# A change to a kernel

A Trainium2 kernel in raw Bass. Each change is traced through the code before it is run; then its result is given, and at the end why.

## The inputs

From the reference program:

~~~python
kernel_name = 'mk_gnn_resnorm_d1_gnn_r32_7b1ed2'
~~~

The reference program's inputs, by name, type and shape:

~~~text
x: float32 [50000, 160]
src: int32 [50000]
dst: int32 [50000]
edge_attr_16: float32 [50000, 16]
edge_attr_4: float32 [50000, 4]
node_vec1: float32 [50000, 1]
L0_gnn_Wfc1: float32 [16, 64]
L0_gnn_Wfc2: float32 [64, 192]
L0_gnn_Wsc0: float32 [64, 64]
L0_gnn_Wsc1: float32 [32, 32]
L0_gnn_Wl1_0: float32 [64, 64]
L0_gnn_Wl1_1: float32 [32, 32]
L0_gnn_Wl2_s: float32 [96, 64]
L0_gnn_Wl2_v: float32 [96, 32]
L0_gnn_Wa: float32 [96, 1]
~~~

## The kernel

This version passes the check below. Parts that the changes do not touch are left out, as marked.

~~~python
from contextlib import ExitStack
import concourse.bass as bass
from concourse import mybir
P = 128
F32 = mybir.dt.float32
I32 = mybir.dt.int32
ALU = mybir.AluOpType
ACT = mybir.ActivationFunctionType
AX_X = mybir.AxisListType.X
MUL0, MUL1 = 64, 32
VEC = 3 * MUL1
D = MUL0 + VEC
FC_IN, FC_H = 16, 64
HID = MUL0 + MUL1
BLOCK = 8
PAIRS = BLOCK // 2
QUAD = 4
GAT_RING = 4
SHA_RING = 6
AHEAD = 2
CONSTANTS = 20
STARTS = 44
GROUP = 4
RING = 4
X_RING = 6
PART = 6
LAST_GROUPS = 4
EPS = 1e-5
XW = 1 + D
G_TURNED = MUL1
G_SPREAD = MUL1 + XW
G_Q = 0, G_SPREAD + MUL0 + 1
G_X1 = G_Q[0] + MUL1, G_Q[1] + MUL1
G_A = G_X1[0] + VEC, G_SPREAD + MUL0
G_X0 = G_A[0] + 1
GW = 2 * (G_X1[1] - G_X1[0])
GATE, CNT, LABEL = 0, 1 + D, 2 + D
SW = 2 + D
AW = 3 + D
RCNT, GRA = SW, SW + 1
HALF = 64
WP = 60
WC_ROWS = 3
WINDOW = WC_ROWS * WP
Y_A = MUL1
Y_C = Y_A + 1 + D
YW = Y_C + 1 + MUL0
W_H = 0
W_W = W_H + 2 * P
W_E0 = W_W + 2 * P
W_E1 = W_E0 + P
W_YA = W_E1 + P
W_Y1 = W_YA + MUL1 + 1 + MUL0
W_SA = W_Y1 + VEC + 1 + MUL0
W_SB = W_SA + P
WC = W_SB + P
LAST = D - P
def gnn_kernel(nc, turned, spread, x_g, src_t, dst_t, dst_rows, sh_t, ea_t, weights, out):
    NP = turned.shape[0]
    T = src_t.shape[1]
    NB = T // BLOCK
    NQ = T // 2
    NS = T // QUAD
    NG = NP // (P * GROUP)
    NT = NP // P
    EP = T * P
    BASE = EP + WINDOW
    ROWS = NP + P
    EARLY = -(-RING * GROUP * WINDOW // (BLOCK * P))
    FILL = max(f for f in range(1, 9) if ROWS // P % f == 0)
    CH = 4
    assert NB > STARTS // 2 + X_RING + 2 and NG // RING > 2 and NG % 2 == 0 and T <= 512 and NT < CH * P
    inv8, inv32 = MUL0 ** -0.5, MUL1 ** -0.5
    inv96 = HID ** -0.5
    inv_fc = FC_H ** -0.5
    rows = nc.dram_tensor("rows", [BASE + ROWS, AW], F32, kind="Internal").ap()
    starts_dram = nc.dram_tensor("starts_dram", [CH * P], F32, kind="Internal").ap()
    with ExitStack() as ctx:
        def sb(name, shape, dt=F32):
            return ctx.enter_context(nc.sbuf_tensor(name, shape, dt))
        def sem(name):
            return ctx.enter_context(nc.semaphore(name))
        ps = ctx.enter_context(nc.psum_tensor("ps", [P, 8, 512], F32))
        wt = sb("wt", [P, WC])
        wy = sb("wy", [P, WC - W_YA])
        ident = sb("ident", [P, P])
        later_mask = sb("later_mask", [P, P])
# ... lines 88 to 102 left out
        wrong = sb("wrong", [P, 1])
# ... lines 104 to 128 left out
        qprod = sb("qprod", [P, QUAD, 3, MUL1])
        t_sb = sb("t_sb", [P, 2, 3, 2, P])
        h_sb = sb("h_sb", [P, 2, 2, P])
        e_sb = sb("e_sb", [P, 2, 4 * P])
        mid = sb("mid", [P, 2, 2, 2, 2, P])
        z = sb("z", [P, 2, 2, 1 + D])
        msg = sb("msg", [P, BLOCK, AW])
# ... lines 136 to 152 left out
        shift = sb("shift", [P, RING, GROUP])
        def scratch(tile, first, dims, dt=F32):
            flat = tile[:].rearrange("p g k w -> p (g k w)")[:, first:first + dims[0] * dims[1]]
            return flat.bitcast(dt).rearrange("p (a b) -> p a b", b=dims[1])
        below = scratch(fin, 0, (CH, T))
# ... lines 158 to 162 left out
        h_ps = ps[:, 0:2, 3 * P:4 * P]
        e_ps = ps[:, 2:4, :]
        w_ps = ps[:, 4:6, :]
        y_ps = [ps[:, n:n + 2, 0:YW] for n in (2, 6)]
        heads_ps = ps[:, 6:8, YW:YW + T // 2]
        wrong_ps = ps[0:1, 6, YW + T // 2:YW + T // 2 + 1]
        g_ps = ps[:, 7, 0:SW]
        xt_ps = ps[:, 0:2, :].rearrange("p c (k e) -> p (c k) e", e=P)
# ... lines 171 to 193 left out
        wy_ready = sem("wy_ready")
# ... lines 195 to 228 left out
        y_ready = [sem(f"y_ready{t}") for t in range(2)]
# ... lines 230 to 272 left out
        def edge_steps(step, between={}):
            for d in range(NS + 3):
                step(d)
                if d in between:
                    between[d]()
        def alive(d, behind):
            return 0 <= d - behind < NS
        def node_steps(engine, step):
            for g in range(NG + 8):
                step(g // RING, g % RING)
        def group_alive(i, b, behind):
            return not isinstance(i, int) or 0 <= RING * i + b - behind < NG
        def group_has(i, b, behind):
            return not isinstance(i, int) or RING * i + b - behind >= 0
        def groups(i, b, behind=0):
            return RING * i + (b - behind + 1)
        def side(h):
            return slice(h * HALF, h * HALF + WP)
        def block_rows(ap, first):
            return ap[bass.ds(first * P, P), :]
        @block.sync
        def _(sp):
# ... lines 295 to 298 left out
            sp.dma_start(srcs[:, 0:2 * BLOCK], src_t[:, 0:2 * BLOCK]).then_inc(srcs_in, 16)
            sp.dma_start(sh_all[:, first[0]], sh_t[:, first[0]]).then_inc(tables_in, 16)
            sp.dma_start(wt[:, 0:W_YA], weights[:, 0:W_YA]).then_inc(weights_in, 16)
            sp.dma_start(ea_all[:, first[1]], ea_t[:, first[1]]).then_inc(weights_in, 16)
            sp.dma_start(srcs[:, 2 * BLOCK:T], src_t[:, 2 * BLOCK:T]).then_inc(more_srcs_in, 16)
            sp.dma_start(wt[:, W_YA:WC], weights[:, W_YA:WC]).then_inc(more_weights_in, 16)
            sp.dma_start(dsts_i[:], dst_t).then_inc(dsts_in, 16)
            with nc.allow_non_contiguous_dma("one number of each tile of edges, once"):
# ... lines 307 to 312 left out
            def load_features(n):
                part = slice((2 + PART * n) * P, min(2 + PART * (n + 1), NB) * P)
                sp.dma_start(ea_all[:, part], ea_t[:, part]).then_inc(features_in[n], 16)
            sp.wait_ge(gathered[QUAD - 1], 16)
            sp.dma_start(sh_all[:, rest], sh_t[:, rest]).then_inc(sh_rest_in, 16)
            load_features(0)
            def store_messages(i):
                for half in range(2):
                    sp.wait_ge(msg_ready[1], PAIRS * i + (2 * half + 2))
                    sp.dma_start(
                        rows[bass.ds(i * (BLOCK * P) + half * (4 * P), 4 * P), :].rearrange(
                            "(p n) w -> p (n w)", n=4),
                        msg[:, 4 * half:4 * half + 4, :].rearrange("p n w -> p (n w)")
                    ).then_inc(messages_out[half], 16)
            def load_nodes(g):
                n = g % X_RING
                sp.dma_start(xin[:, n].rearrange("p k w -> p (k w)"), block_rows(x_g, g)
                             ).then_inc(x_in[n], 16)
# ... lines 331 to 363 left out
            with sp.If(is_general != 0):
                store_messages(NB - 1)
                for half in range(2):
                    sp.wait_ge(messages_out[half], 16 * NB)
                sp.wait_ge(pads_out, 16)
                sp.wait_ge(zeros_set, 2)
# ... lines 370 to 378 left out
                def load_tile(t):
                    sp.dma_start(g_msg[:], rows[bass.ds(t * P, P), :]).then_inc(g_loaded, 16)
                    sp.dma_start(g_dst[:], dst_rows[bass.ds(t * P, P)].partition_broadcast(P)
                                 ).then_inc(g_loaded, 16)
# ... lines 383 to 389 left out
            with sp.Else():
                for half in range(2):
                    sp.wait_ge(messages_out[half], 16 * EARLY)
                for b in range(RING):
                    load_windows(0, b)
                store_messages(NB - 1)
                for half in range(2):
                    sp.wait_ge(messages_out[half], 16 * NB)
                sp.wait_ge(pads_out, 16)
            def step(i, b):
                if group_alive(i, b, 0):
                    if group_has(i, b, RING):
                        load_windows(i, b)
                    if group_has(i, b, RING) and group_alive(i, b, RING - X_RING):
                        sp.wait_ge(pre_ready, groups(i, b, RING))
                        sp.wait_ge(ra_ready, groups(i, b, RING))
                        load_nodes(RING * (i - 1) + b + X_RING)
                if b % 2 == 1 and group_alive(i, b, 8) and RING * i + b - 8 < NG - LAST_GROUPS:
                    sp.wait_ge(fin_ready, groups(i, b, 8))
                    sp.dma_start(block_rows(out, i * (RING // 2) + (b - 9) // 2),
                                 fin[:, b - 1:b + 1].rearrange("p g k w -> p (g k w)")
                                 ).then_inc(stored[b // 2], 16)
# ... lines 412 to 419 left out
            for g in range(2):
                sp.wait_ge(fin_ready, NG - 2 + g)
                sp.wait_ge(last_fin_ready, 1 + g)
                sp.dma_start(block_rows(out, n)[:, g * half:(g + 1) * half],
                             fin[:, 2 * (n % 2) + g].rearrange("p k w -> p (k w)")
                             ).then_inc(stored[n % 2], 16)
# ... lines 426 to 428 left out
        def _(pool):
# ... lines 430 to 438 left out
            def more_constants():
                for ap, pattern, base, mult in (
                        (column[:], [[1, P]], 0, 0),
                        (tile_base[:], [[GROUP * P, NG], [P, 2]], 0, 0),
# ... lines 443 to 446 left out
                    nc.gpsimd.iota(ap.bitcast(I32), pattern=pattern, base=base,
                                   channel_multiplier=mult).then_inc(iotas_set, 1)
                pool.wait_ge(iotas_set, 6)
                nc.gpsimd.iota(tile_base[side(1), :].bitcast(I32),
# ... lines 451 to 462 left out
            def step(d):
                if not alive(d, 0):
                    return
                if d == 2 * BLOCK // QUAD:
                    pool.wait_ge(more_srcs_in, 16)
                for k in range(2):
                    slot = d % GAT_RING * 2 + k
                    if d >= GAT_RING:
                        pool.wait_ge(t_ready, 2 * (d - GAT_RING) + k + 1)
                    pool.sem_inc(gather_go, 1)
                    for t, of, first in ((0, turned, G_TURNED), (1, spread, G_SPREAD)):
                        tile = QUAD * d + 2 * k + t
                        pool.indirect_dma_start(
                            out=gat[:, slot, first:first + of.shape[1]], out_offset=None, in_=of,
                            in_offset=bass.IndirectOffsetOnAxis(ap=srcs[:, tile:tile + 1], axis=0)
                        ).then_inc(gathered[2 * slot + t], 16)
            def find_windows():
                pool.wait_ge(at_tile_i_ready, 1)
                for c in range(CH):
                    pool.indirect_dma_start(
                        out=picked[:, c, :], out_offset=None,
                        in_=dst_rows.rearrange("(t p) -> t p", p=P),
                        in_offset=bass.IndirectOffsetOnAxis(ap=at_tile_i[:, c:c + 1], axis=0)
                    ).then_inc(picked_in, 16)
            edge_steps(step, {CONSTANTS: more_constants, STARTS - 6: find_windows})
            pool.wait_ge(prepared, 1)
            with pool.If(pool.value_load(general_i[0:1, 0:1], min_val=0, max_val=1) != 0):
                with pool.Fori(0, T) as t:
# ... lines 491 to 493 left out
                    pool.indirect_dma_start(
                        out=rows, out_offset=bass.IndirectOffsetOnAxis(ap=g_row[:, 0:1], axis=0),
                        in_=g_sum[:], in_offset=None, compute_op=ALU.add).then_inc(g_added, 16)
            def step(i, b):
                b0, b3 = b % 2, (b - 3) % 2
                if group_alive(i, b, 0):
                    n = (RING * i + b) % X_RING
                    pool.wait_ge(x_in[n], 16 * ((RING * i + b) // X_RING + 1))
                    if group_has(i, b, 2):
                        pool.wait_ge(xt_ready, groups(i, b, 2))
                    nc.gpsimd.tensor_tensor(
                        xa[:, b0, GROUP, :].rearrange("p (k w) -> p k w", k=GROUP),
                        xin[:, n, :, 1 + P:XW],
                        xin[:, n, :, 0:1].broadcast_to([P, GROUP, LAST]), ALU.mult)
                    nc.gpsimd.tensor_tensor(
                        xa[:, b0, 0:GROUP, :], xin[:, n, :, 1:1 + P],
                        xin[:, n, :, 0:1].broadcast_to([P, GROUP, P]), ALU.mult
                    ).then_inc(xa_ready, 1)
                    pool.wait_ge(win_in[b], 16 * GROUP * (i + 1))
                    if group_has(i, b, 2):
                        pool.wait_ge(hot_ready, groups(i, b, 2))
                    nc.gpsimd.tensor_tensor(
                        lab[:, b0], win[:, b, :, :, LABEL],
                        tile_base[:, bass.ds((RING * i + b) * 2, 2)].unsqueeze(2)
                        .broadcast_to([P, 2, WC_ROWS]), ALU.subtract).then_inc(lab_ready, 1)
                if group_alive(i, b, 3):
                    slot = (b - 3) % RING
                    pool.wait_ge(agg_ready, groups(i, b, 3))
                    pool.wait_ge(pre_ready, groups(i, b, 3))
                    if group_has(i, b, 3 + RING):
                        pool.wait_ge(fin_ready, groups(i, b, 3 + RING))
                    nc.gpsimd.tensor_tensor(res[:, slot], agg[:, b3], pre[:, b3], ALU.add
                                            ).then_inc(res_ready, 1)
            node_steps(pool, step)
        @block.tensor
        def _(pe):
            pe.wait_ge(weights_in, 32)
            pe.wait_ge(consts_ready, 4)
            def first_layer(q):
                if q >= 1:
                    pe.wait_ge(h_out, 2 * q)
                    pe.wait_ge(t_out, 2 * q)
                if q % 2 == 0 and q // 2 >= 2 and (q // 2 - 2) % PART == 0:
                    pe.wait_ge(features_in[(q // 2 - 2) // PART], 16)
                for k in range(2):
                    half = slice(k * 4 * FC_IN, (k + 1) * 4 * FC_IN)
                    w = W_H + q % 2 * P
                    nc.tensor.matmul(h_ps[:, k], wt[half, w:w + P], eas[half, q // 2, :],
                                     start=True, stop=True)
            def turn(q, k):
                pe.wait_ge(q_ready, q + 1)
                slot = q % GAT_RING * 2 + k
                nc.tensor.transpose(t_ps[:, k, 0, :], gat[:, slot, G_X0:G_X0 + P], ident[:])
                for t in range(2):
                    last = nc.tensor.transpose(t_ps[:, k, 1 + t, :],
                                               gat[:, slot, G_Q[t]:G_Q[t] + P], ident[:])
                last.then_inc(t_ready, 1)
            def weigh(q):
                b = q % 2
                pe.wait_ge(t_out, 2 * q + 2)
                for t in range(2):
                    if q >= 2:
                        pe.wait_ge(msg_ready[t], 2 * (q - 2) + 1)
                    if q >= 1:
                        pe.wait_ge(e_out[t], q)
                    nc.tensor.matmul(e_ps[:, t, 2 * P:4 * P], wt[:, W_E1:W_E1 + P],
                                     t_sb[:, b, 1 + t].rearrange("p k e -> p (k e)"),
                                     start=True, stop=True)
                for t in range(2):
                    half = slice(t * MUL0, (t + 1) * MUL0)
                    last = nc.tensor.matmul(e_ps[:, t, 0:2 * P], wt[half, W_E0:W_E0 + P],
                                            t_sb[half, b, 0].rearrange("p k e -> p (k e)"),
                                            start=True, stop=True)
                last.then_inc(e_ready, 1)
                pe.wait_ge(h_out, 2 * q + 2)
                if q >= 1:
                    for t in range(2):
                        pe.wait_ge(mid_ready[t], q)
                for c in range(2):
                    w = W_W + c * P
                    for t in range(2):
                        half = slice(t * FC_H, (t + 1) * FC_H)
                        last = nc.tensor.matmul(w_ps[:, t, 2 * c * P:2 * (c + 1) * P],
                                                wt[half, w:w + P],
                                                h_sb[half, b].rearrange("p k e -> p (k e)"),
                                                start=True, stop=True)
                last.then_inc(w_ready, 1)
            def combine(q, k):
                p, y = 2 * q + k, y_ps[k]
                if p == 1:
                    pe.wait_ge(heads_out, 2)
                for t in range(2):
                    if p == 0:
                        pe.wait_ge(wy_ready, 8)
                    pe.wait_ge(mid_ready[t], q + 1)
                    if k == 0:
                        pe.wait_ge(e_out[t], min(q + 2, NS))
                    if q >= 1:
                        pe.wait_ge(msg_ready[t], p - 1)
                    nc.tensor.matmul(y[:, t, 0:W_Y1 - W_YA], mid[:, q % 2, t, 0, k, :],
                                     wy[:, 0:W_Y1 - W_YA], start=True, stop=True)
                    nc.tensor.matmul(y[:, t, W_Y1 - W_YA:YW], mid[:, q % 2, t, 1, k, :],
                                     wy[:, W_Y1 - W_YA:W_SA - W_YA],
                                     start=True, stop=True).then_inc(y_ready[t], 1)
            def step(d):
                if alive(d, 0):
                    first_layer(d)
                for k in range(2):
                    if alive(d, 0):
                        turn(d, k)
                    if alive(d, 3):
                        combine(d - 3, k)
                if alive(d, 1):
                    weigh(d - 1)
            def spread_heads():
                pe.wait_ge(heads_ready, 1)
                for n in range(2):
                    last = nc.tensor.matmul(heads_ps[:, n, :], ones[0:1, :],
                                            heads[:, n * (T // 2):(n + 1) * (T // 2)],
                                            start=True, stop=True)
                last.then_inc(heads_spread, 1)
                pe.wait_ge(wrong_ready, 1)
                nc.tensor.matmul(wrong_ps, wrong[:], ones[:, 0:1], start=True,
                                 stop=True).then_inc(wrong_summed, 1)
            edge_steps(step, {1: spread_heads})
            pe.wait_ge(prepared, 1)
            with pe.If(pe.value_load(general_i[0:1, 0:1], min_val=0, max_val=1) != 0):
                with pe.Fori(0, T) as t:
                    pe.wait_ge(g_same_ready, t + 1)
                    nc.tensor.matmul(g_ps, g_same[:], g_msg[:, 0:SW], start=True,
                                     stop=True).then_inc(g_summed, 1)
            def step(i, b):
                if group_alive(i, b, 0):
                    if group_has(i, b, 1):
                        pe.wait_ge(xt_out, groups(i, b, 1))
                    pe.wait_ge(xa_ready, groups(i, b))
                    for k in range(GROUP + 1):
                        last = nc.tensor.transpose(xt_ps[:, k, :], xa[:, b % 2, k, :], ident[:])
                    last.then_inc(xt_ready, 1)
                if group_alive(i, b, 1):
                    b1 = (b - 1) % 2
                    pe.wait_ge(hot_ready, groups(i, b, 1))
                    if group_has(i, b, 3):
                        pe.wait_ge(agg_ready, groups(i, b, 3))
                    for k in range(2):
                        for c in range(WC_ROWS):
                            for h in range(2):
                                last = nc.tensor.matmul(
                                    agg_ps[b1][:, 2 * h + k, 0:SW], hot[side(h), b1, k, c, :],
                                    win[side(h), (b - 1) % RING, k, c, 0:SW],
                                    start=c == 0, stop=c == WC_ROWS - 1)
                    last.then_inc(agg_done, 1)
                    pe.wait_ge(xt_out, groups(i, b, 1))
                    if group_has(i, b, 2):
                        pe.wait_ge(pre_ready, groups(i, b, 2))
                    for k in range(GROUP):
                        nc.tensor.matmul(sca_ps[:, k, :], xt[:, b1, k, :],
                                         wy[:, W_SA - W_YA:W_SB - W_YA], start=True, stop=True)
                    last = nc.tensor.matmul(scb_ps.rearrange("p k w -> p (k w)"),
                                            xt[:, b1, GROUP, :],
                                            wy[:, W_SB - W_YA:WC - W_YA], start=True, stop=True)
                    last.then_inc(sc_ready, 1)
            for t in range(2):
                pe.wait_ge(msg_ready[t], NQ)
            node_steps(pe, step)
        @block.scalar
        def _(act):
            act.wait_ge(consts_ready, 4)
            nc.scalar.activation(std[:, 0, 0:1], eps[:], ACT.Silu).then_inc(table_ready, 1)
            def take_turned(q, k):
                p, b = 2 * q + k, q % 2
                act.wait_ge(t_ready, p + 1)
                if q >= 2:
                    act.wait_ge(w_ready, q - 1)
                    act.wait_ge(e_ready, q - 1)
                nc.scalar.activation(h_sb[:, b, k, :], h_ps[:, k], ACT.Silu,
                                     scale=FC_IN ** -0.5).then_inc(h_out, 1)
                nc.scalar.activation(t_sb[:, b, :, k, :], t_ps[:, k], ACT.Copy).then_inc(t_out, 1)
            def take_second(q, k):
                p = 2 * q + k
                for t in range(2):
                    act.wait_ge(y_ready[t], p + 1)
                    if p >= 2:
                        act.wait_ge(msg_ready[t], p - 1)
                    nc.scalar.activation(z[:, k, t, 0:1 + MUL0], y_ps[k][:, t, Y_C:YW],
                                         ACT.Copy).then_inc(zc_ready[t], 1)
            def step(d):
                for k in range(2):
                    if alive(d, 0):
                        take_turned(d, k)
                    if alive(d, 3):
                        take_second(d - 3, k)
                if alive(d, 1):
                    q = d - 1
                    act.wait_ge(e_ready, q + 1)
                    for t in range(2):
                        if q >= 1:
                            act.wait_ge(mid_ready[t], q)
                        nc.scalar.activation(e_sb[:, t, :], e_ps[:, t], ACT.Copy
                                             ).then_inc(e_out[t], 1)
            edge_steps(step)
            def take_std(g):
                past = g % RING
                act.wait_ge(stats_ready, g + 1)
                if g >= RING:
                    act.wait_ge(rstd_ready, g + 1 - RING)
                else:
                    act.wait_ge(table_ready, 1)
                nc.scalar.activation(std[:, past], stats[:, past, :, 2], ACT.Sqrt,
                                     scale=1.0 / D, bias=eps[:, 0:1]).then_inc(std_ready, 1)
            def normalise(g, tiles):
                past = g % RING
                act.wait_ge(shift_ready, g + 1)
                if g >= RING:
                    act.wait_ge(stored[past // 2], 16 * (g // RING))
                for k in range(tiles):
                    last = nc.scalar.activation(fin[:, past, k, :], res[:, past, k, :],
                                                ACT.Identity, bias=shift[:, past, k:k + 1],
                                                scale=rstd[:, past, k:k + 1])
                last.then_inc(fin_ready, 1)
            def step(i, b):
                b0, old = b % 2, RING * i + b - 5
                if 0 <= old <= NG - LAST_GROUPS:
                    take_std(old)
                if old == NG - LAST_GROUPS:
                    take_std(old + 1)
                if group_alive(i, b, 0):
                    act.wait_ge(xt_ready, groups(i, b))
                    if group_has(i, b, 2):
                        act.wait_ge(sc_ready, groups(i, b, 2))
                    nc.scalar.activation(xt[:, b0, 0:GROUP].rearrange("p k e -> p (k e)"),
                                         ps[:, 0, :], ACT.Copy)
                    nc.scalar.activation(xt[:, b0, GROUP], xt_ps[:, GROUP, :], ACT.Copy
                                         ).then_inc(xt_out, 1)
                if group_alive(i, b, 2):
                    act.wait_ge(coef_ready, groups(i, b, 2))
                    if group_has(i, b, 4):
                        act.wait_ge(res_ready, groups(i, b, 4))
                    for k in range(GROUP):
                        last = nc.scalar.activation(agg[:, b0, k, :], agg_ps[b0][:, k, 1:1 + D],
                                                    ACT.Copy, scale=coef[:, b0, k:k + 1])
                    last.then_inc(agg_ready, 1)
                if 0 <= old < NG - LAST_GROUPS:
                    normalise(old, GROUP)
                elif old == NG - LAST_GROUPS:
                    take_std(old + 2)
                    normalise(old, GROUP)
                    normalise(old + 2, GROUP)
                    take_std(old + 3)
                    normalise(old + 3, GROUP // 2)
            node_steps(act, step)
        @block.vector
        def _(dve):
            dve.wait_ge(tables_in, 16)
            dve.wait_ge(consts_ready, 4)
            def slots(q):
                return slice(q % GAT_RING * 2, q % GAT_RING * 2 + 2)
            def prepare(q):
                ring = q % SHA_RING
# ... lines 753 to 761 left out
                nc.vector.tensor_tensor(
                    sha[:, ring].rearrange("p (k t) m -> p k t m", t=2),
                    shs[:, QUAD * q:QUAD * (q + 1), :].rearrange("p (k t) m -> p k t m", t=2),
                    a.broadcast_to([P, 2, 2, 4]), ALU.mult).then_inc(sha_ready, 1)
                tiles = gat[:, slots(q), :].rearrange("p k (t w) -> p (k t) w", t=2)
                if q >= 1:
                    dve.wait_ge(q_ready, q)
                dve.wait_ge(sha_ready, q + 1)
                nc.vector.tensor_tensor(
                    qprod[:],
                    tiles[:, :, G_X1[0]:G_X1[0] + VEC].rearrange("p t (m u) -> p t m u", m=3),
                    sha[:, ring, :, 1:4].unsqueeze(3).broadcast_to([P, QUAD, 3, MUL1]),
                    ALU.mult).then_inc(qprod_ready, 1)
                dve.wait_ge(qprod_ready, q + 1)
                nc.vector.tensor_reduce(tiles[:, :, G_Q[0]:G_Q[0] + MUL1],
                                        qprod[:].rearrange("p t m u -> p t u m"), AX_X,
                                        ALU.add).then_inc(q_ready, 1)
            def multiply(q, t):
                dve.wait_ge(w_ready, q + 1)
                dve.wait_ge(e_out[t], q + 1)
                if q >= 2:
                    dve.wait_ge(y_ready[t], 2 * (q - 2) + 2)
                nc.vector.tensor_tensor(
                    mid[:, q % 2, t].rearrange("p c k e -> p (c k e)"), w_ps[:, t], e_sb[:, t],
                    ALU.mult).then_inc(mid_ready[t], 1)
            def label(q):
                half = slice(q % 2 * QUAD, (q % 2 + 1) * QUAD)
                if q >= 2:
                    dve.wait_ge(messages_out[q % 2], 16 * (q // 2))
                nc.vector.tensor_copy(msg[:, half, LABEL], dsts[:, QUAD * q:QUAD * (q + 1)]
                                      ).then_inc(label_ready, 1)
            def finish(q, k):
                p, ring, y = 2 * q + k, q % SHA_RING, y_ps[k]
                for t in range(2):
                    n = 2 * k + t
                    dve.wait_ge(zc_ready[t], p + 1)
                    if p >= 2:
                        dve.wait_ge(msg_ready[t], p - 1)
                    nc.vector.tensor_tensor(
                        z[:, k, t, 1 + MUL0:].rearrange("p (m v) -> p m v", m=3),
                        y[:, t, 0:MUL1].unsqueeze(1).broadcast_to([P, 3, MUL1]),
                        sha[:, ring, n, 1:4].unsqueeze(2).broadcast_to([P, 3, MUL1]),
                        ALU.mult).then_inc(zb_ready[t], 1)
                    dve.wait_ge(zb_ready[t], p + 1)
                    nc.vector.scalar_tensor_tensor(
                        out=msg[:, q % 2 * QUAD + n, 0:1 + D], in0=y[:, t, Y_A:Y_C],
                        scalar=sha[:, ring, n, 0:1], in1=z[:, k, t, :],
                        op0=ALU.mult, op1=ALU.add).then_inc(msg_ready[t], 1)
            def step(d):
                if alive(d, 2):
                    multiply(d - 2, 0)
                if alive(d, 3):
                    label(d - 3)
                    finish(d - 3, 0)
                if alive(d, 2):
                    multiply(d - 2, 1)
                if alive(d, 3):
                    finish(d - 3, 1)
                if alive(d, -AHEAD):
                    prepare(d + AHEAD)
            def prepare_order():
                dve.wait_ge(order_in, 48)
                nc.vector.tensor_copy(heads[:], heads_i[:]).then_inc(heads_ready, 1)
                nc.vector.tensor_tensor(greater, seq[:, 0, :], seq[:, 1, :],
                                        ALU.is_gt).then_inc(greater_ready, 1)
                dve.wait_ge(greater_ready, 1)
                nc.vector.tensor_reduce(wrong[:], greater, AX_X, ALU.add
                                        ).then_inc(wrong_ready, 1)
            def take_heads():
                dve.wait_ge(heads_spread, 1)
                dve.wait_ge(wrong_summed, 1)
                nc.vector.tensor_copy(heads_all[:], heads_ps).then_inc(heads_out, 1)
                nc.vector.tensor_copy(wrong_sum[:], wrong_ps).then_inc(heads_out, 1)
            def prepare_tiles():
# ... lines 836 to 840 left out
                for c in range(CH):
                    last = nc.vector.tensor_scalar(below[:, c, :],
                                                   heads_all[:].rearrange("p n t -> p (n t)"),
                                                   bound[:, c:c + 1], None, ALU.is_lt)
                last.then_inc(below_ready, 1)
                dve.wait_ge(below_ready, 1)
# ... lines 847 to 853 left out
            def clear():
                nc.vector.memset(zeros[:], 0.0).then_inc(zeros_set, 1)
                nc.vector.memset(g_sum[:], 0.0).then_inc(zeros_set, 1)
            def prepare_starts():
                dve.wait_ge(picked_in, 16 * CH)
                nc.vector.tensor_tensor(picked_below, picked,
                                        bound[:].unsqueeze(2).broadcast_to([P, CH, P]),
                                        ALU.is_lt).then_inc(picked_below_ready, 1)
                dve.wait_ge(picked_below_ready, 1)
                nc.vector.tensor_reduce(in_tile[:], picked_below, AX_X, ALU.add
                                        ).then_inc(in_tile_ready, 1)
                dve.wait_ge(in_tile_ready, 1)
                nc.vector.scalar_tensor_tensor(out=starts[:], in0=at_tile[:], scalar=float(P),
                                               in1=in_tile[:], op0=ALU.mult, op1=ALU.add
                                               ).then_inc(starts_ready, 1)
            def prepare_flag():
# ... lines 870 to 876 left out
                dve.wait_ge(heads_out, 2)
                nc.vector.scalar_tensor_tensor(out=general[:], in0=widest[:],
                                               scalar=float(WINDOW), in1=wrong_sum[:],
                                               op0=ALU.is_gt, op1=ALU.add
                                               ).then_inc(over_ready, 1)
                dve.wait_ge(over_ready, 1)
                nc.vector.tensor_scalar(general[:], general[:], 1.0, None, ALU.min
                                        ).then_inc(general_ready, 1)
                nc.vector.tensor_tensor(moved_start[:], node_base[:], start_row[:, 0:NT],
                                        ALU.subtract).then_inc(moved_start_ready, 1)
                dve.wait_ge(general_ready, 1)
                nc.vector.tensor_copy(general_i[:], general[:])
                dve.wait_ge(moved_start_ready, 1)
                nc.vector.scalar_tensor_tensor(out=start_i[:], in0=moved_start[:],
                                               scalar=general[:, 0:1],
                                               in1=start_row[:, 0:NT], op0=ALU.mult, op1=ALU.add
                                               ).then_inc(prepared, 1)
            prepare(0)
            dve.wait_ge(more_weights_in, 16)
            nc.vector.tensor_scalar(wy[:, 0:W_Y1 - W_YA], wt[:, W_YA:W_Y1], inv_fc * inv8 * inv96,
                                    None, ALU.mult).then_inc(wy_ready, 1)
            nc.vector.tensor_scalar(wy[0:MUL1, W_Y1 - W_YA:W_SA - W_YA], wt[0:MUL1, W_Y1:W_SA],
                                    inv_fc * inv32 * inv96 * 3 ** -0.5, None,
                                    ALU.mult).then_inc(wy_ready, 1)
            for m in range(3):
                part = slice((m + 1) * MUL1, (m + 2) * MUL1)
                nc.vector.tensor_scalar(wy[part, W_Y1 - W_YA:W_SA - W_YA], wt[part, W_Y1:W_SA],
                                        inv_fc * inv32 * inv96, None,
                                        ALU.mult).then_inc(wy_ready, 1)
            nc.vector.tensor_scalar(wy[0:MUL0, W_SA - W_YA:W_SB - W_YA], wt[0:MUL0, W_SA:W_SB],
                                    inv8, None, ALU.mult).then_inc(wy_ready, 1)
            nc.vector.tensor_scalar(wy[MUL0:P, W_SA - W_YA:W_SB - W_YA], wt[MUL0:P, W_SA:W_SB],
                                    inv32, None, ALU.mult).then_inc(wy_ready, 1)
            nc.vector.tensor_scalar(wy[:, W_SB - W_YA:WC - W_YA], wt[:, W_SB:WC], inv32,
                                    None, ALU.mult).then_inc(wy_ready, 1)
            dve.wait_ge(dsts_in, 16)
            nc.vector.tensor_copy(dsts[:], dsts_i[:]).then_inc(dsts_ready, 1)
            dve.wait_ge(dsts_ready, 1)
            for q in range(1, AHEAD):
                prepare(q)
            edge_steps(step, {0: prepare_order, 1: take_heads, CONSTANTS + 2: prepare_tiles,
                              CONSTANTS + 4: clear, STARTS: prepare_starts,
                              STARTS + 10: prepare_flag})
            dve.wait_ge(prepared, 1)
            with dve.If(dve.value_load(general_i[0:1, 0:1], min_val=0, max_val=1) != 0):
                dve.wait_ge(mask_ready, 1)
                dve.wait_ge(zeros_set, 2)
                with dve.Fori(0, T) as t:
                    dve.wait_ge(g_loaded, 32 * t + 32)
                    nc.vector.tensor_scalar(g_same[:], g_dst[:], g_msg[:, LABEL:AW], None,
                                            ALU.is_equal).then_inc(g_same_ready, 1)
                    nc.vector.tensor_tensor(g_moved[:], g_spare[:], g_msg[:, LABEL:AW],
                                            ALU.subtract).then_inc(g_spare_ready, 1)
                    dve.wait_ge(g_same_ready, t + 1)
                    nc.vector.tensor_tensor(g_junk[:], g_same[:], later_mask[:], ALU.mult
                                            ).then_inc(g_later_ready, 1)
                    dve.wait_ge(g_later_ready, t + 1)
# ... lines 934 to 937 left out
                    nc.vector.tensor_scalar(g_moved[:], g_moved[:], g_later[:, 0:1],
                                            float(BASE), ALU.mult, ALU.add
                                            ).then_inc(g_offset_ready, 1)
                    dve.wait_ge(g_offset_ready, t + 1)
# ... lines 942 to 945 left out
            def take_stats(b, c):
                return nc.vector.bn_stats(
                    stats[:, b, 2 * c:2 * c + 2, :].rearrange("p k n -> p (k n)"),
                    res[:, b, 2 * c:2 * c + 2, :].rearrange("p k w -> p w k"))
            def finish_last():
                def whole_stats(g):
                    dve.wait_ge(res_ready, g + 1)
                    dve.wait_ge(shift_ready, g + 1 - RING)
                    take_stats(g % RING, 0)
                    take_stats(g % RING, 1).then_inc(stats_ready, 1)
                def take_shift(g):
                    past = g % RING
                    dve.wait_ge(std_ready, g + 1)
                    dve.wait_ge(fin_ready, g + 1 - RING)
                    nc.vector.reciprocal(rstd[:, past], std[:, past]).then_inc(rstd_ready, 1)
                    dve.wait_ge(rstd_ready, g + 1)
                    nc.vector.scalar_tensor_tensor(
                        out=shift[:, past], in0=stats[:, past, :, 1], scalar=-1.0,
                        in1=rstd[:, past], op0=ALU.mult, op1=ALU.mult
                    ).then_inc(shift_ready, 1)
                def normalise(g, first):
                    past = g % RING
                    dve.wait_ge(shift_ready, g + 1)
                    dve.wait_ge(stored[past // 2], 16 * (g // RING))
                    for k in range(first, GROUP):
                        last = nc.vector.tensor_scalar(
                            fin[:, past, k, :], res[:, past, k, :], rstd[:, past, k:k + 1],
                            shift[:, past, k:k + 1], ALU.mult, ALU.add)
                    last.then_inc(last_fin_ready, 1)
                whole_stats(NG - 2)
# ... lines 976 to 981 left out
            def step(i, b):
# ... lines 983 to 986 left out
                if group_alive(i, b, 2):
                    nodes = (RING * i + b - 2) % X_RING
                    g = groups(i, b, 2)
                    dve.wait_ge(agg_done, g)
                    nc.vector.tensor_scalar(cnt[:, b0], agg_ps[b0][:, :, CNT], 1.0, None,
                                            ALU.max).then_inc(cnt_ready, 1)
                    dve.wait_ge(sc_ready, g)
# ... lines 994 to 1008 left out
                if group_alive(i, b, 2):
                    dve.wait_ge(rcnt_ready, g)
                    nc.vector.tensor_tensor(ra[:, b0], agg_ps[b0][:, :, RCNT], xin[:, nodes, :, 0],
                                            ALU.mult).then_inc(ra_ready, 1)
                if group_alive(i, b, 4) and i * RING + b - 4 < NG - 2:
                    take_stats(b, 1).then_inc(stats_ready, 1)
                if group_alive(i, b, 2):
                    dve.wait_ge(ra_ready, g)
                    nc.vector.tensor_tensor(agg_ps[b0][:, :, GRA], agg_ps[b0][:, :, GATE],
                                            ra[:, b0], ALU.mult).then_inc(gra_ready, 1)
                if group_alive(i, b, 5) and i * RING + b - 5 < NG - 3:
                    dve.wait_ge(std_ready, groups(i, b, 5))
# ... lines 1021 to 1023 left out
                if group_alive(i, b, 2):
                    dve.wait_ge(gra_ready, g)
                    nc.vector.tensor_tensor(coef[:, b0], agg_ps[b0][:, :, GRA], ra[:, b0],
                                            ALU.mult).then_inc(coef_ready, 1)
                if group_alive(i, b, 0):
                    dve.wait_ge(lab_ready, groups(i, b))
# ... lines 1030 to 1035 left out
                        .broadcast_to([P, 2 * WC_ROWS, P]), ALU.is_equal).then_inc(hot_ready, 1)
                if group_alive(i, b, 5) and i * RING + b - 5 < NG - 3:
                    dve.wait_ge(rstd_ready, groups(i, b, 5))
                    nc.vector.scalar_tensor_tensor(
                        out=shift[:, past], in0=stats[:, past, :, 1], scalar=-1.0,
                        in1=rstd[:, past], op0=ALU.mult, op1=ALU.mult
                    ).then_inc(shift_ready, 1)
            node_steps(dve, step)
def pack_weights(np, Wfc1, Wfc2, Wsc0, Wsc1, Wl1_0, Wl1_1, Wl2_s, Wl2_v, Wa):
    w = np.zeros((P, WC), np.float32)
    for k in range(2):
        for q in range(2):
            for s in range(2):
                row = ((k * 2 + q) * 2 + s) * FC_IN
                col = W_H + q * P + s * FC_H
                w[row:row + FC_IN, col:col + FC_H] = Wfc1
    for s in range(2):
        half = slice(s * MUL0, (s + 1) * MUL0)
        rows = slice(s * FC_H, (s + 1) * FC_H)
        w[rows, W_W:W_W + P] = Wfc2[:, 0:P]
        col = W_W + P
        w[rows, col:col + MUL1] = Wfc2[:, P + MUL1:]
        for m in range(3):
            w[rows, col + (m + 1) * MUL1:col + (m + 2) * MUL1] = Wfc2[:, P:P + MUL1]
        for c in range(2):
            w[half, W_E0 + c * MUL0:W_E0 + (c + 1) * MUL0] = Wl1_0
    w[MUL0:P, W_YA:W_YA + MUL1] = Wl2_v[:MUL0]
    w[0:MUL0, W_YA + MUL1] = Wa[:MUL0, 0]
    w[0:MUL0, W_YA + MUL1 + 1:W_Y1] = Wl2_s[:MUL0]
    for m in range(3):
        part = slice((m + 1) * MUL1, (m + 2) * MUL1)
        w[part, W_E1 + part.start:W_E1 + part.stop] = Wl1_1
        w[part, W_Y1 + m * MUL1:W_Y1 + (m + 1) * MUL1] = Wl2_v[MUL0:]
    w[0:MUL1, W_E1:W_E1 + MUL1] = Wl1_1
    w[0:MUL1, W_Y1 + VEC] = Wa[MUL0:, 0]
    w[0:MUL1, W_Y1 + VEC + 1:W_SA] = Wl2_s[MUL0:]
    w[0:MUL0, W_SA:W_SA + MUL0] = Wsc0
    for n in range(2):
        part = slice(MUL0 + n * MUL1, MUL0 + (n + 1) * MUL1)
        w[part, W_SA + part.start:W_SA + part.stop] = Wsc1
    for n in range(4):
        part = slice(n * MUL1, (n + 1) * MUL1)
        w[part, W_SB + part.start:W_SB + part.stop] = Wsc1
    return w
def by_component(v):
    return v.reshape(-1, MUL1, 3).transpose(0, 2, 1).reshape(-1, VEC)
def unpack(out):
    out = out.reshape(-1, P, 2 * GROUP, D).transpose(0, 2, 1, 3).reshape(-1, D).copy()
    out[:, MUL0:] = out[:, MUL0:].reshape(-1, 3, MUL1).transpose(0, 2, 1).reshape(-1, VEC)
    return out
def kernel(x, src, dst, edge_attr_16, edge_attr_4, node_vec1, **weights):
    import numpy as np
    import concourse.bacc as bacc
    from concourse.bass_utils import run_bass_kernel_spmd
    x, src, dst, ea, sh, a = (np.asarray(v) for v in
                              (x, src, dst, edge_attr_16, edge_attr_4, node_vec1))
    named = {k.removeprefix("L0_gnn_"): np.asarray(v) for k, v in weights.items()}
    N, E = x.shape[0], src.shape[0]
    NP = (N // (2 * GROUP * P) + 1) * 2 * GROUP * P
    T = -(-E // (BLOCK * P)) * BLOCK
    EP = T * P
    def rows(v, n, fill=0):
        return np.concatenate([v, np.full((n - v.shape[0],) + v.shape[1:], fill, v.dtype)])
    def tiles(v):
        v = v.reshape(T // 4, P, 4, -1).transpose(1, 0, 2, 3)
        return np.ascontiguousarray(v).reshape(P, -1)
    def by_group(v, n):
        return np.ascontiguousarray(v.reshape(-1, n, P, v.shape[1]).transpose(0, 2, 1, 3)
                                    ).reshape(v.shape[0] // n, -1)
    dst_p = rows(dst, EP, NP - 1)
    x0, x1 = x[:, :MUL0], by_component(x[:, MUL0:])
    gap = np.zeros((N, MUL1), x.dtype)
    arrays = {
        "turned": rows(np.concatenate([x1, a, x0], 1), NP),
        "spread": rows(np.concatenate([x0, a, gap, x1], 1), NP),
        "x_g": by_group(rows(np.concatenate([a, x0, x1], 1), NP), GROUP),
        "src_t": tiles(rows(src, EP)),
        "dst_t": tiles(dst_p),
        "dst_rows": rows(dst, EP + P, NP - 1),
        "sh_t": tiles(rows(sh, EP)),
        "ea_t": np.ascontiguousarray(
            rows(ea, EP).reshape(T // BLOCK, 2, P, 2, 2, FC_IN).transpose(3, 1, 4, 5, 0, 2)
        ).reshape(P, T // BLOCK * P),
        "weights": pack_weights(np, **named),
    }
    nc = bacc.Bacc("TRN2", target_bir_lowering=False, num_devices=1)
    args = [nc.dram_tensor(name, v.shape, mybir.dt.from_np(v.dtype), kind="ExternalInput").ap()
            for name, v in arrays.items()]
    out = nc.dram_tensor("out", (NP // (2 * GROUP), 2 * GROUP * D), F32, kind="ExternalOutput").ap()
# ... lines 1125 to 1128 left out
~~~

## The check

Each version is built for the chip and then run in the instruction-level simulator with its race detector on. The run must end, and the outputs must be finite and agree with the reference within bounds. A version can fail by a data race, a semaphore race, a deadlock, NaN or inf, wrong values, a read of memory that it has not written, or a refusal by the build. The simulator fills memory that was never written with NaN and refuses most reads of bytes that still belong to an earlier tile.

## Change 1, to the kernel above

~~~diff
--- before.py
+++ after.py
@@ -53,7 +53,8 @@
 W_Y1 = W_YA + MUL1 + 1 + MUL0
 W_SA = W_Y1 + VEC + 1 + MUL0
 W_SB = W_SA + P
-WC = W_SB + P
+W_Y1B = W_SB + P
+WC = W_Y1B + VEC + 1 + MUL0
 LAST = D - P
 def gnn_kernel(nc, turned, spread, x_g, src_t, dst_t, dst_rows, sh_t, ea_t, weights, out):
     NP = turned.shape[0]
@@ -556,9 +557,14 @@
                         pe.wait_ge(msg_ready[t], 2 * (q - 2) + 1)
                     if q >= 1:
                         pe.wait_ge(e_out[t], q)
-                    nc.tensor.matmul(e_ps[:, t, 2 * P:4 * P], wt[:, W_E1:W_E1 + P],
-                                     t_sb[:, b, 1 + t].rearrange("p k e -> p (k e)"),
-                                     start=True, stop=True)
+                for n in range(2):
+                    for t in range(2):
+                        half = slice(n * HALF, (n + 1) * HALF)
+                        made = slice((n + t) % 2 * HALF, ((n + t) % 2 + 1) * HALF)
+                        nc.tensor.matmul(e_ps[made, t, 2 * P:4 * P],
+                                         wt[half, W_E1 + half.start:W_E1 + half.stop],
+                                         t_sb[half, b, 1 + t].rearrange("p k e -> p (k e)"),
+                                         start=True, stop=True)
                 for t in range(2):
                     half = slice(t * MUL0, (t + 1) * MUL0)
                     last = nc.tensor.matmul(e_ps[:, t, 0:2 * P], wt[half, W_E0:W_E0 + P],
@@ -584,7 +590,7 @@
                     pe.wait_ge(heads_out, 2)
                 for t in range(2):
                     if p == 0:
-                        pe.wait_ge(wy_ready, 8)
+                        pe.wait_ge(wy_ready, 12)
                     pe.wait_ge(mid_ready[t], q + 1)
                     if k == 0:
                         pe.wait_ge(e_out[t], min(q + 2, NS))
@@ -592,8 +598,9 @@
                         pe.wait_ge(msg_ready[t], p - 1)
                     nc.tensor.matmul(y[:, t, 0:W_Y1 - W_YA], mid[:, q % 2, t, 0, k, :],
                                      wy[:, 0:W_Y1 - W_YA], start=True, stop=True)
+                    of = (W_Y1, W_Y1B)[t] - W_YA
                     nc.tensor.matmul(y[:, t, W_Y1 - W_YA:YW], mid[:, q % 2, t, 1, k, :],
-                                     wy[:, W_Y1 - W_YA:W_SA - W_YA],
+                                     wy[:, of:of + VEC + 1 + MUL0],
                                      start=True, stop=True).then_inc(y_ready[t], 1)
             def step(d):
                 if alive(d, 0):
@@ -651,7 +658,7 @@
                                          wy[:, W_SA - W_YA:W_SB - W_YA], start=True, stop=True)
                     last = nc.tensor.matmul(scb_ps.rearrange("p k w -> p (k w)"),
                                             xt[:, b1, GROUP, :],
-                                            wy[:, W_SB - W_YA:WC - W_YA], start=True, stop=True)
+                                            wy[:, W_SB - W_YA:W_Y1B - W_YA], start=True, stop=True)
                     last.then_inc(sc_ready, 1)
             for t in range(2):
                 pe.wait_ge(msg_ready[t], NQ)
@@ -895,19 +902,18 @@
             dve.wait_ge(more_weights_in, 16)
             nc.vector.tensor_scalar(wy[:, 0:W_Y1 - W_YA], wt[:, W_YA:W_Y1], inv_fc * inv8 * inv96,
                                     None, ALU.mult).then_inc(wy_ready, 1)
-            nc.vector.tensor_scalar(wy[0:MUL1, W_Y1 - W_YA:W_SA - W_YA], wt[0:MUL1, W_Y1:W_SA],
-                                    inv_fc * inv32 * inv96 * 3 ** -0.5, None,
-                                    ALU.mult).then_inc(wy_ready, 1)
-            for m in range(3):
-                part = slice((m + 1) * MUL1, (m + 2) * MUL1)
-                nc.vector.tensor_scalar(wy[part, W_Y1 - W_YA:W_SA - W_YA], wt[part, W_Y1:W_SA],
-                                        inv_fc * inv32 * inv96, None,
-                                        ALU.mult).then_inc(wy_ready, 1)
+            for t, of, width in ((0, W_Y1, W_SA - W_Y1), (1, W_Y1B, WC - W_Y1B)):
+                for m in range(4):
+                    part = slice((m + 2 * t) % 4 * MUL1, ((m + 2 * t) % 4 + 1) * MUL1)
+                    nc.vector.tensor_scalar(wy[part, of - W_YA:of - W_YA + width],
+                                            wt[part, of:of + width],
+                                            inv_fc * inv32 * inv96 * (1 if m else 3 ** -0.5),
+                                            None, ALU.mult).then_inc(wy_ready, 1)
             nc.vector.tensor_scalar(wy[0:MUL0, W_SA - W_YA:W_SB - W_YA], wt[0:MUL0, W_SA:W_SB],
                                     inv8, None, ALU.mult).then_inc(wy_ready, 1)
             nc.vector.tensor_scalar(wy[MUL0:P, W_SA - W_YA:W_SB - W_YA], wt[MUL0:P, W_SA:W_SB],
                                     inv32, None, ALU.mult).then_inc(wy_ready, 1)
-            nc.vector.tensor_scalar(wy[:, W_SB - W_YA:WC - W_YA], wt[:, W_SB:WC], inv32,
+            nc.vector.tensor_scalar(wy[:, W_SB - W_YA:W_Y1B - W_YA], wt[:, W_SB:W_Y1B], inv32,
                                     None, ALU.mult).then_inc(wy_ready, 1)
             dve.wait_ge(dsts_in, 16)
             nc.vector.tensor_copy(dsts[:], dsts_i[:]).then_inc(dsts_ready, 1)
@@ -1054,9 +1060,10 @@
         rows = slice(s * FC_H, (s + 1) * FC_H)
         w[rows, W_W:W_W + P] = Wfc2[:, 0:P]
         col = W_W + P
-        w[rows, col:col + MUL1] = Wfc2[:, P + MUL1:]
-        for m in range(3):
-            w[rows, col + (m + 1) * MUL1:col + (m + 2) * MUL1] = Wfc2[:, P:P + MUL1]
+        for m in range(4):
+            made = col + (m + 2 * s) % 4 * MUL1
+            part = Wfc2[:, P:P + MUL1] if m else Wfc2[:, P + MUL1:]
+            w[rows, made:made + MUL1] = part
         for c in range(2):
             w[half, W_E0 + c * MUL0:W_E0 + (c + 1) * MUL0] = Wl1_0
     w[MUL0:P, W_YA:W_YA + MUL1] = Wl2_v[:MUL0]
@@ -1069,6 +1076,9 @@
     w[0:MUL1, W_E1:W_E1 + MUL1] = Wl1_1
     w[0:MUL1, W_Y1 + VEC] = Wa[MUL0:, 0]
     w[0:MUL1, W_Y1 + VEC + 1:W_SA] = Wl2_s[MUL0:]
+    for half in range(2):
+        other = slice((1 - half) * HALF, (2 - half) * HALF)
+        w[half * HALF:(half + 1) * HALF, W_Y1B:WC] = w[other, W_Y1:W_SA]
     w[0:MUL0, W_SA:W_SA + MUL0] = Wsc0
     for n in range(2):
         part = slice(MUL0 + n * MUL1, MUL0 + (n + 1) * MUL1)
~~~

### Trace

1. Inventory, in diff order.
 - Constants: `W_Y1B = W_SB + P`, and `WC` grows by VEC + 1 + MUL0 = 161 columns, in `wt`, `wy` and the weights input.
 - `weigh`: the two K=128, M=128 products with `W_E1` become four K=64, M=64 products into `e_ps[made, t, 256:512]`, banks 2 and 3. The waits move ahead of all four.
 - `combine`: the `wy_ready` threshold goes from 8 to 12, and the second operand comes from `W_Y1` or `W_Y1B` by t.
 - `scb_ps` product: its end is now `W_Y1B`.
 - Vector preparation of `wy`: eight scaled copies replace four, and the `W_SB` copy ends at `W_Y1B`.
 - `pack_weights`: the s=1 columns after `W_W + P` are rotated by 64, and `W_Y1B` is filled with swapped halves.

2. Does the longer table stay consistent? `wt[:, W_YA:WC]` is loaded whole under `more_weights_in`, and the host array is `np.zeros((P, WC))`. Growth is 161 × 4 = 644 bytes in each of `wt` and `wy`, 1288 bytes per partition. The SBUF total cannot be formed, because many allocations are left out. The printed fixed-width uses, `scb_ps` and the `W_SB` copy, both stop at `W_Y1B`, so each still has 128 columns.

3. Are the four products arithmetically right? `W_E1` holds `Wl1_1` in four 32-by-32 diagonal blocks, so each 64-by-64 diagonal block holds everything its rows need.
 - n=0, t=0: rows 0-63 give outputs 0-63, bank 2.
 - n=0, t=1: rows 0-63 give outputs 64-127, bank 3.
 - n=1, t=0: rows 64-127 give outputs 64-127, bank 2.
 - n=1, t=1: rows 64-127 give outputs 0-63, bank 3.
 Together they cover all 128 partitions of both banks. Each moving operand is [64, 256] and each output is 256 fp32, within one bank. Starts at 0 and 64 are legal tile positions. No fp32 location is left unwritten before `e_sb` is copied.

4. Does the rotated t=1 layout meet matching factors? In `t_sb[:, b, 2]` the q block is rows 0-31 and the components are rows 32-127. After the swap, q is at 64-95, component 1 at 96-127, component 2 at 0-31 and component 3 at 32-63.
 For s=1, `made = col + (m + 2 * s) % 4 * MUL1` gives offsets 64, 96, 0 and 32 for m=0..3, and m=0 takes `Wfc2[:, P + MUL1:]`. `mid` for t=1 therefore multiplies matching rows. `W_Y1B` rows 0-63 are old rows 64-127 and the reverse, filled after all `W_Y1` rows. Values close.

5. Are the scale factors and the count right? For t=0 the parts start at 0, 32, 64 and 96, with 3^-0.5 only on part 0. For t=1 they start at 64, 96, 0 and 32, with 3^-0.5 on 64-95, which is q. The increments are 1 + 8 + 3 = 12, matching `pe.wait_ge(wy_ready, 12)`. Every partition of both 161-column regions is written before that wait opens. The second product's output width is YW - 97 = 258 - 97 = 161, which matches. Source and output of each copy start in the same quadrant.

6. Can the moved waits deadlock? At q=0 there are none. At q=2 both `msg_ready[t] >= 1` and both `e_out[t] >= 2` come before the first product. Formerly t=0's product ran before t=1's waits, but it incremented nothing. Both waits already preceded `e_ready`. At q=NS-1 the thresholds are 2(NS-3)+1 and NS-1, supplied by earlier stages. No new cycle appears.

7. Can a product land under a reader of another engine? Banks 2 and 3 also hold `y_ps[0]`, columns 0:258. `msg_ready[t] >= 2(q-2)+1` says that its latest Vector read is done, and that instruction waited for ScalarE's `zc_ready`. `e_out[t] >= q` closes the previous read of `e_ps`. Cross-engine use is closed, including columns 256 and 257.

8. Can TensorE writes collide with each other? Name the products A (0,0) bank 2, B (0,64) bank 3, C (64,64) bank 2 and D (64,0) bank 3. They are four disjoint 64-by-64 areas of the array. The Trainium skill's TensorE page says products on distinct tiles overlap, starting about 4 ns apart, and keep only start and end order. A and C therefore write bank 2 together from row tiles 0 and 64, and B and D do so in bank 3. Their quadrants differ: 0-1 against 2-3. The PSUM page quotes the vendor that different row tiles cannot access one bank at the same time and that software must order them. Its measured error is for one bank and quadrant, so A with C alone stays unsettled.

9. What follows C? The next product is `e_ps[:, 0, 0:2 * P]` with `wt[0:64, W_E0:W_E0 + P]`: row tile 0, all four quadrants of bank 2. C used rows 64-127 and wrote quadrants 2-3 of that bank. Their array rows are disjoint, and only D, also on rows 64-127, lies between them. No wait lies between C and this product. The last product, rows 64-127 into all of bank 3, stands likewise after B, which used rows 0-63 and wrote quadrants 2-3 of bank 3; the row-0 product between them shares B's rows, so C is the closer case.
 In the old code the predecessor used all 128 rows, so it shared rows with each `W_E0` product, while the two `W_E0` products had separate banks. That separation is gone in bank 2 for quadrants 2-3, and different columns (256:512 against 0:256) do not help, since collision is by bank and quadrant. The measurement named one tiling mode; whether changing from 64-by-64 to 64-by-128 tiles drains the array, the Trainium skill does not say. The pattern occurs for every q from 0 to NS-1.

10. Does completion order rescue it? `last.then_inc(e_ready, 1)` covers all six products, because products finish in order. That protects the ScalarE reader; it does not keep two in-flight products from writing one bank in the same cycle. `start=True` on each is harmless, as none accumulates and clearing bits leaves data.

11. Weighing: layout, weights, counts and waits all close. The remaining exposure is concurrent writing of banks 2 and 3 from different row tiles, strongest at C followed by the first `W_E0` product in quadrants 2-3 of bank 2. It is met in the first `weigh`, before any output. It is possible rather than certain, because the mode change may serialise. The forecast is a PSUM bank conflict, with a clean pass as the main alternative.

Verdict before the run: it fails with a data race (chance of passing: 45 in 100).

### Result

The version passed the check. It also gave the right result on a Trainium2 chip.

## Why change 1 passed

A near version failed with a data race:

~~~text
PsumBankConflict: PSUM bank conflict (core 0): PE WRITE(ps) and the earlier PE WRITE(ps) both use PSUM bank 3, partitions 0-31, and nothing orders them: the earlier instruction is PE instruction #52 and engine PE is only synchronized with PE instructions through #39. PSUM collision: two Tensor Engine matmuls from different row tiles (stationary operands at SBUF partitions 64 and 0, tiling mode 64x128) write the same PSUM bank quadrant (partitions 0-127 and 0-127) without ordering. The PE array runs different row tiles of one tiling mode concurrently; on trn2 this is NRT error 1004 (PSUM_COLLISION) at 4 or more fp32 columns per matmul and silently wrong sums at 1-2 columns.
[cut]
~~~

From that version to this one (the hunks that bear on the fault; 8 others are left out):

~~~diff
--- before.py
+++ after.py
@@ -557,7 +558,12 @@
                     if q >= 1:
                         pe.wait_ge(e_out[t], q)
-                    nc.tensor.matmul(e_ps[:, t, 2 * P:4 * P], wt[:, W_E1:W_E1 + P],
-                                     t_sb[:, b, 1 + t].rearrange("p k e -> p (k e)"),
-                                     start=True, stop=True)
+                for n in range(2):
+                    for t in range(2):
+                        half = slice(n * HALF, (n + 1) * HALF)
+                        made = slice((n + t) % 2 * HALF, ((n + t) % 2 + 1) * HALF)
+                        nc.tensor.matmul(e_ps[made, t, 2 * P:4 * P],
+                                         wt[half, W_E1 + half.start:W_E1 + half.stop],
+                                         t_sb[half, b, 1 + t].rearrange("p k e -> p (k e)"),
+                                         start=True, stop=True)
                 for t in range(2):
                     half = slice(t * MUL0, (t + 1) * MUL0)
@@ -593,11 +599,7 @@
                     nc.tensor.matmul(y[:, t, 0:W_Y1 - W_YA], mid[:, q % 2, t, 0, k, :],
                                      wy[:, 0:W_Y1 - W_YA], start=True, stop=True)
-                first = W_Y1 - W_YA
-                split = first + 2 * MUL1
-                for t, rows, cols in ((0, slice(0, HALF), slice(split, YW)),
-                                      (1, slice(HALF, P), slice(first, split)),
-                                      (1, slice(0, HALF), slice(split, YW)),
-                                      (0, slice(HALF, P), slice(first, split))):
-                    nc.tensor.matmul(y[:, t, cols], mid[rows, q % 2, t, 1, k, :], wy[rows, cols],
+                    of = (W_Y1, W_Y1B)[t] - W_YA
+                    nc.tensor.matmul(y[:, t, W_Y1 - W_YA:YW], mid[:, q % 2, t, 1, k, :],
+                                     wy[:, of:of + VEC + 1 + MUL0],
                                      start=True, stop=True).then_inc(y_ready[t], 1)
             def step(d):
~~~

The riskiest place is the run of half-height products in `weigh`. The deciding rule is given by the message and the PSUM page: two matmuls from different row tiles of one tiling mode may not write one bank and quadrant unordered.

The four 64x64 products keep it through `made = slice((n + t) % 2 * HALF, ((n + t) % 2 + 1) * HALF)`. In bank 2, rows 0-63 write partitions 0-63 and rows 64-127 write 64-127; in bank 3 the two are exchanged. The following `W_E0` products are 64x128, and each t has its own bank.

The near version split the second product of `combine` over `rows`, while each half wrote all partitions through `y[:, t, cols]`. Its t=1 entries, `slice(HALF, P)` then `slice(0, HALF)`, are the likely pair: bank 3, stationary starts 64 and 0, mode 64x128. Different columns did not help. Here `mid[:, q % 2, t, 1, k, :]` uses all 128 rows in one product, so no second row tile exists. The swapped `W_Y1B` rows match t=1's rotated layout. The message limits the conflict to one mode, and the simulator accepted the 64x64 to 64x128 change. The chip run gave the right result, which does not prove that this change of mode is always ordered.

The trace in hindsight. Step 9 went wrong. It took C, 64x64 into partitions 64-127 of bank 2, against `wt[half, W_E0:W_E0 + P]`, 64x128 into the same bank, as a likely conflict. It noticed that the measured collision names one tiling mode, yet step 11 ranked the cross-mode pair as the leading risk on the assumption that tiles of two modes overlap. Grouping the products by mode shows `made` separating quadrants within 64x64 and `e_ps[:, t, 0:2 * P]` separating banks within 64x128. No same-mode pair from different row tiles shares a bank and quadrant.

Step 8 left A with C unsettled. The PSUM page's measured TensorE case needs one bank and quadrant, which A and C do not share; its quoted vendor sentence is wider, forbidding one bank at all, so the page is not of one voice. The layout, scale, count and wait checks in steps 3 to 7 hold.

To carry over. When full-height matmuls are split into row tiles, list each product's tiling mode, row tile, bank and output quadrants, and check that different row tiles of one mode never write the same bank and quadrant unordered; disjoint columns do not separate them.
